# Windowed attention with local convolution, then a top-two expert feed-forward layer

A Trainium2 kernel in raw Bass, and a series of changes to it. Each change is traced through the code, then its result is given.

The first phase runs `body(g)` on the four compute engines over sixteen groups of four token tiles: scores, softmax, value products and output projection, with a residual and statistics in `x1` and `st`. Eight batches of two groups then normalise tokens, take gate logits, choose two experts and give each token a place in one of 28 expert-pair classes in `rows_hbm`. The second phase runs 91 blocks: PE transposes rows in `rows_t`, `ffn1` and `ffn2` apply the two experts of a block, ACT applies Gelu, the vector engine's `combine` weights the two results, and Pool scatters them to `out`. Blocks 20 to 47 read `wrec` directly, while the others read weights copied into the ring `wcur` according to two tables built on the chip. Semaphores alone order the engines; `hold` is a PE matmul into `banks[1]` whose result nobody uses.

## The inputs

The reference program's inputs, by name, type and shape:

~~~text
x: float32 [32, 16, 16, 64]
L0_conv_w_q: float32 [1, 1, 64, 256]
L0_conv_w_k: float32 [1, 1, 64, 256]
L0_conv_w_v: float32 [1, 1, 64, 256]
L0_conv_w_local: float32 [3, 3, 256, 256]
L0_conv_b_local: float32 [256]
L0_conv_w_out: float32 [1, 1, 256, 64]
L0_conv_b_out: float32 [64]
L0_ffn_Wg: float32 [64, 8]
L0_ffn_bg: float32 [8]
L0_ffn_W1: float32 [8, 64, 256]
L0_ffn_b1: float32 [8, 256]
L0_ffn_W2: float32 [8, 256, 64]
L0_ffn_b2: float32 [8, 64]
~~~

## The kernel

This version passes the check below. Parts that the changes do not touch are left out, as marked.

~~~python
import itertools
import numpy as np
import concourse.bass as bass
from concourse import mybir
from contextlib import ExitStack
F32 = mybir.dt.float32
F16 = mybir.dt.float16
U32 = mybir.dt.uint32
ACT = mybir.ActivationFunctionType
ALU = mybir.AluOpType
AX = mybir.AxisListType
B, HI, WI, C = 32, 16, 16, 64
HEADS, DK, WSZ = 8, 32, 8
HC = HEADS * DK
E, HID = 8, 256
P = 128
WT = WSZ * WSZ
NT = B * HI * WI // P
TG = 4
NG = NT // TG
GT = TG * P
IG = GT // (HI * WI)
PAIRS = HEADS // 2
TAPS = 9
PADW = WI + 4
PADH = HI + 2
KH = HID // P
BT = 2 * TG
CLS = E * (E - 1) // 2
CAP = NT * P
DYN = NT - 1
BLOCKS = CLS + DYN
NOROW = NT * P
ROW = 2 * C + 4
# ... lines 35 to 37 left out
REC = R_B2 + C // 2
SLOTS = 22
REACH = 6
LANES = 16
GANG = 4
EPS_C, EPS_T = 1e-6, 1e-5
SCALE = DK ** -0.5
XS = 16.0
WS = 16.0
def at(g, per, extra):
    return g * per + extra
def sh(g, d):
    return g + d
def real(g):
    return 0 <= g < NG
def is_step(g, s):
    return g == s
def tile(g, u):
    return sh(g, u // TG), u % TG
def idx(g, per, extra=0):
    return at(g, per, extra)
def wait(eng, sem, value):
    if value > 0:
        eng.wait_ge(sem, value)
def steps(body, first, last):
    for s in range(first, last + 1):
        body(s)
TP = (TAPS + 1) // 2
QT = NT // 4
LOADS = (0, QT // 2, QT, 2 * QT, 3 * QT, NT)
LAST = NG + 3
BATCH = [(2 * b, 2) for b in range(NG // 2)]
NB = len(BATCH)
LATE = NG // 2 - 3
SHARED = NG // 2 - 2
def stats_slot(b):
    return 4 * (BATCH[b][0] + BATCH[b][1] + 1) + 2
STEADY = dict(norm=(1, 2, 3), halves=(4, 5, 6, 7), low=(6, 8), turned=9, xs=10, gate=10, gate_out=11, logits=11, top=(12, 12),
              index=(13, 13), classes=(13, 14), tanh=15, ranks=15, ranks_out=15, weights=16, place=17,
              send=(18, 19, 20, 21, 22, 23, 24, 25))
PLANS = {b: STEADY for b in range(3)}
# ... lines 79 to 87 left out
def parts(b, step, g, u):
    slots = PLANS[b].get(step, ())
    return [k for k, slot in enumerate(slots if isinstance(slots, tuple) else (slots,)) if stats_slot(b) + slot == 4 * g + u]
def due(step, g, u):
    return [(b, k) for b in range(NB) for k in parts(b, step, g, u)]
EARLY = 5
FIRST = TG * (BATCH[EARLY][0] + BATCH[EARLY][1]) - CLS
REST = DYN - FIRST
HEAD = 7
TABLE = FIRST + 5
def full_of(j):
    if j < FIRST:
        return j
    return j - CLS if j >= FIRST + CLS else None
def block_of(d):
    return d if d < FIRST else d + CLS
PAIR_OF = list(itertools.combinations(range(E), 2))
def groups(b):
    return range(BATCH[b][0], BATCH[b][0] + BATCH[b][1])
def tiles_of(b):
    return range(TG * BATCH[b][0], TG * (BATCH[b][0] + BATCH[b][1]))
def program(nc, x, w_q, w_k, w_v, w_local, b_local, w_out, b_out, wg, bg, w1, b2, w2b1, cst, cst16, rows_hbm, out):
    ctx = ExitStack()
    with ctx:
        def sb(name, shape, dt=F32):
            return ctx.enter_context(nc.sbuf_tensor(name, shape, dt))
        def sem(name):
            return ctx.enter_context(nc.semaphore(name))
# ... lines 116 to 211 left out
        def records(flat, first, count):
            return [flat[:, first + k * 2 * REC:first + (k + 1) * 2 * REC].rearrange("p (x r) -> p x r", x=2) for k in range(count)]
# ... lines 214 to 225 left out
        RING = len(wcur)
        SENT_FROM = RING - 10
        banks = [ctx.enter_context(nc.psum_tensor(f"bank{i}", [P, 512], F32)) for i in range(8)]
# ... lines 229 to 342 left out
        def rt_bank(b):
            return turn[XT] if b < LATE else turn[XSWAP]
        def gate_words(b):
            return rt_bank(b)[:, 0:TG * BATCH[b][1] * 2 * E]
        def rank_words(b):
            return turn[X16][:, 2 * P:2 * P + (TG * BATCH[b][1] + 1) * CLS]
# ... lines 349 to 353 left out
        def half(bank):
            return bank[:, 0:256].bitcast(F16)
        def weights_of(j):
            if full_of(j) is None:
                lo, hi = PAIR_OF[j - FIRST]
                return wrec[:, lo:hi + 1:hi - lo]
            return wcur[full_of(j) % RING]
        def values_of(eng, words, most):
            _, values = nc.values_load_multi_w_load_instructions(
                words, engines=[eng.engine], min_val=0, max_val=most,
                skip_runtime_bounds_check_because="the table is written on the chip from counts that lie in this range")
            return values
        @block.sync
        def _(sp):
            def load_x(k):
                tiles = slice(LOADS[k], LOADS[k + 1])
                sp.dma_start(x_sb[:, tiles, :], x_tiles[:, tiles, :]).then_inc(x_in[k], 16)
# ... lines 371 to 414 left out
        def _(pool):
# ... lines 416 to 451 left out
                def of_tile(a):
                    return a[:, bass.ds(idx(g, TG), TG)].unsqueeze(2).broadcast_to([P, TG, C])
# ... lines 454 to 463 left out
            def link(ins):
                pool_n[0] += 1
                ins.then_inc(ln2_step, 1)
            def linked():
                pool.wait_ge(ln2_step, pool_n[0])
# ... lines 469 to 510 left out
            def send(b, k):
# ... lines 512 to 518 left out
                nc.gpsimd.indirect_dma_start(out=rows_hbm, out_offset=bass.IndirectOffsetOnAxis(ap=posu[:, t:t + 1], axis=0),
                                             in_=rowb[:, t], in_offset=None, bounds_check=CLS * CAP - 1,
                                             oob_is_err=False).then_inc(sent[int(b > EARLY)], 16)
            def body(g):
                nn = sh(g, 2)
                for u in range(TG):
# ... lines 525 to 535 left out
                    if real(t):
# ... lines 537 to 540 left out
                        for k in range(2):
                            ins = nc.gpsimd.tensor_tensor(
                                pn[:, v % 2, :].rearrange("p (a y k c) -> p a k y c", a=PAIRS, k=2, c=WSZ)[:, :, k],
                                pe_[:, v % 2].rearrange("p (a k) (y c) -> p a k y c", k=2, c=WSZ)[:, :, k],
                                rs[:, v % 2, k::2].unsqueeze(2).unsqueeze(3).broadcast_to([P, PAIRS, WSZ, WSZ]), ALU.mult)
                        ins.then_inc(pn_ready, 1)
                        if real(nn):
                            normalise(nn, u)
            steps(body, 0, LAST)
            for j in range(BLOCKS):
# ... lines 551 to 557 left out
                nc.gpsimd.indirect_dma_start(out=out, out_offset=bass.IndirectOffsetOnAxis(ap=idx_j, axis=0),
                                             in_=ob[:, j % LANES], in_offset=None, bounds_check=NT * P - 1,
                                             oob_is_err=False).then_inc(stored[j % LANES], 16)
            for k in range(LANES):
                pool.wait_ge(stored[k], 16 * len(range(k, BLOCKS, LANES)))
        @block.scalar
        def _(act):
            act.dma_start(wo_h[:], w_out[0, 0].rearrange("(h d) o -> d h o", d=DK)).then_inc(wout_in, 16)
            act.dma_start(wo_sb[:], w_out[0, 0].rearrange("(k i) o -> i k o", i=P)).then_inc(wout_in, 16)
            act.dma_start(cst_sb[:], cst).then_inc(cst_in, 16)
            act.dma_start(seq16[:], cst16).then_inc(cst_in, 16)
            act.wait_ge(wT_done, 1)
            nc.scalar.copy(wqT[:], banks[0][0:DK, :].rearrange("p (h c) -> p h c", h=HEADS)
                           .unsqueeze(2).broadcast_to([DK, HEADS, 2, C])).then_inc(qk_ready, 1)
            act.wait_ge(wT_done, 2)
            nc.scalar.copy(wvTh[:], banks[2][0:DK, :].rearrange("p (h c) -> p h c", h=HEADS)).then_inc(v_ready, 1)
            nc.scalar.copy(wvT[:], banks[3][:, 0:2 * C].rearrange("p (k c) -> p k c", k=2)).then_inc(v_ready, 1)
            act.wait_ge(sq_in, 1)
            nc.scalar.sqrt(vb[:, 0:QT // 2], va[:, 0:QT // 2]).then_inc(sq_done, 1)
            def token_halves(b, k):
                tiles = tiles_of(b)
                wait(act, ln2_ready, b + 1)
                for t in tiles[2 * k:2 * k + 2]:
# ... lines 581 to 587 left out
                    if t % TG == TG - 1:
                        ins.then_inc(high2_ready, 1)
            def second_xs(b):
                n = TG * BATCH[b][1]
                wait(act, xt2_done, b + 1)
                wait(act, gate_done, b)
                nc.scalar.copy(xs2[:, 0:n * P], rt_bank(b)[:].bitcast(F16)[:, 0:n * P]).then_inc(xs2_ready, 1)
            def gate_out(b):
                n = TG * BATCH[b][1]
# ... lines 597 to 609 left out
            def conv_weights_out(u):
# ... lines 611 to 624 left out
                if u == 3:
                    act.wait_ge(cw_done, 1)
                    nc.scalar.mul(cv32[:, 8 * C:], banks[3][0:C, 0:C], WS).then_inc(cw_ready, 1)
                    act.wait_ge(cw_done, 2)
                    nc.scalar.mul(cv32[:, 0:8 * C], banks[4][0:C, :], WS).then_inc(cw_ready, 1)
            def body(g):
                nxt = sh(g, 1)
                for u in range(TG):
# ... lines 633 to 659 left out
                    if real(t):
                        wait(act, sub_ready, at(t, TG, v + 1))
                        wait(act, pn_ready, at(t, TG, v - 1))
                        wait(act, sum_ready, at(t, TG, v - 1))
# ... lines 664 to 673 left out
                    if real(t):
                        wait(act, z_done, at(t, TG, v + 1))
                        wait(act, att_done, at(t, 1, -1))
                        nc.scalar.copy(zs[:, t % 2, v], zb[:].rearrange("p (a b) -> p a b", a=PAIRS)).then_inc(z_ready, 1)
                    if is_step(g, -1) and u == 3:
# ... lines 679 to 683 left out
                    if is_step(g, 3):
# ... lines 685 to 687 left out
                        if u == 3:
                            nc.scalar.copy(rec16[:, :, 2 * R_B2:2 * REC], b2s).then_inc(w1_high, 1)
                    prv = sh(g, -1)
                    if u == TG - 1 and real(prv):
                        wait(act, att_done, at(prv, 1, 1))
                        wait(act, yt_done, at(prv, 1, -1))
                        nc.scalar.activation(ys[:, prv % 2, :], attb[:], ACT.Identity, scale=1.0 / (XS * WS), bias=ybias[:, 0:1]).then_inc(y_ready, 1)
# ... lines 695 to 719 left out
            def rows_t(j):
                wait(act, xt3_done, j + 1)
                wait(act, hid_done, 2 * (j - 2))
                nc.scalar.copy(xtt[:, j % 3], half(xtb[j % 2])[:, 0:P]).then_inc(xt3_ready, 1)
            rows_t(0)
            rows_t(1)
            for j in range(BLOCKS):
                wait(act, ffn2_done, j - 1)
                for q in range(4):
                    if q == 2 and j + 2 < BLOCKS:
# ... lines 730 to 732 left out
                    nc.scalar.activation(hh[:, j % 2, q], hidb[j % 2][x][:, k * P:(k + 1) * P], ACT.Gelu, scale=1.0 / (XS * WS),
                                         bias=weights_of(j)[:, x, R_B1 + k:R_B1 + k + 1]).then_inc(gelu_ready, 1)
        @block.vector
        def _(dve):
            n = [0]
            def link(ins):
                n[0] += 1
                ins.then_inc(dve_step, 1)
                dve.wait_ge(dve_step, n[0])
            rn = [0]
            def rstep(ins):
                rn[0] += 1
                ins.then_inc(route_step, 1)
                return rn[0]
            def rlink(ins):
                dve.wait_ge(route_step, rstep(ins))
            def variance(eps, lo, hi):
                me, qe, mo, qo = (st[:, lo:hi, k] for k in (1, 2, 4, 5))
# ... lines 751 to 759 left out
            def rsqrt(count, lo, hi):
                r, a, b_, v = (t[:, lo:hi] for t in (rstd, va, vb, vc))
                dve.wait_ge(sq_done, count)
                link(nc.vector.reciprocal(r, b_))
                link(nc.vector.tensor_tensor(b_, r, r, ALU.mult))
                link(nc.vector.tensor_tensor(a, b_, v, ALU.mult))
                link(nc.vector.tensor_scalar(a, a, -0.5 * XS, 1.5 * XS, ALU.mult, ALU.add))
                nc.vector.tensor_tensor(r, r, a, ALU.mult).then_inc(rstd_ready, 1)
                dve.wait_ge(rstd_ready, count)
# ... lines 769 to 780 left out
            dve.wait_ge(wT_done, 1)
            nc.vector.tensor_copy(wkT[:], banks[1][0:DK, :].rearrange("p (h c) -> p h c", h=HEADS)).then_inc(qk_ready, 1)
            statistics(0, QT // 2)
            dve.wait_ge(stats1_ready, QT // 2)
            variance(EPS_C, 0, QT // 2)
            rsqrt(1, 0, QT // 2)
            def normalise(g, src, hb):
                b = g % 2
                for v in range(TG):
                    ins = nc.vector.tensor_scalar(xn[:, b, v], src[:, idx(g, TG, v), :], mean[:, bass.ds(idx(g, TG, v), 1)],
                                                  rstd[:, bass.ds(idx(g, TG, v), 1)], ALU.subtract, ALU.mult)
                ins.then_inc(half_ready, 1)
                wait(dve, half_ready, at(g, 2, hb + 1))
                nc.vector.tensor_copy(hl[:, b, :, 0, :], xn[:, b]).then_inc(half_ready, 1)
# ... lines 795 to 797 left out
            def gate_logits(b):
                n = TG * BATCH[b][1]
                gl = gx[:, b % 2, 0:n]
                wait(dve, gate_out_ready, b + 1)
                rlink(nc.vector.scalar_tensor_tensor(lg[:, 0:n], gl[:, :, 0], 1.0 / (XS * WS),
                                                     bg_sb[:].unsqueeze(1).broadcast_to([P, n, E]), ALU.mult, ALU.add))
                nc.vector.scalar_tensor_tensor(lg[:, 0:n], gl[:, :, 1], 1.0 / (XS * WS), lg[:, 0:n], ALU.mult, ALU.add).then_inc(lg_ready, 1)
# ... lines 805 to 809 left out
            def top_index(b, k):
# ... lines 811 to 813 left out
                rstep(ins)
            def classes(b, part):
                n = TG * BATCH[b][1]
                one, two = (first2[:, k, 0:n] for k in range(2))
                low, high = (pair[:, k, 0:n] for k in range(2))
                fall, tied, signed = (gs[:, k, 0:n] for k in range(3))
                c0, c1, c2 = (cid[:, k, 0:n] for k in range(3))
                if part == 0:
                    dve.wait_ge(route_step, rn[0])
                    rstep(nc.vector.tensor_copy(first2[:, :, 0:n].rearrange("p k t -> p t k"), topi[:, 0:n, 0:2]))
                    rlink(nc.vector.tensor_tensor(fall, top[:, 0:n, 1], top[:, 0:n, 0], ALU.subtract))
                    rstep(nc.vector.tensor_tensor(tied, one, two, ALU.subtract))
                    rstep(nc.vector.tensor_tensor(low, one, two, ALU.min))
                    rstep(nc.vector.tensor_tensor(high, one, two, ALU.max))
                if part == 1:
                    dve.wait_ge(route_step, rn[0])
                    rstep(nc.vector.scalar_tensor_tensor(tied, tied, 0.0, fall, ALU.is_gt, ALU.mult))
                    rlink(nc.vector.tensor_scalar(c0, low, -1.0, 2.0 * E - 3.0, ALU.mult, ALU.add))
                    wait(dve, tanh_ready, b)
                    nc.vector.scalar_tensor_tensor(signed, tied, 2.0, fall, ALU.mult, ALU.subtract).then_inc(gap_ready, 1)
                    rlink(nc.vector.tensor_tensor(c1, c0, low, ALU.mult))
                    rlink(nc.vector.scalar_tensor_tensor(c2, c1, 0.5, high, ALU.mult, ALU.add))
                    if b == 0:
                        dve.wait_ge(cst_in, 32)
                    wait(dve, rank_done, b)
                    if b > 0 and BATCH[b][1] < BATCH[b - 1][1]:
                        rlink(nc.vector.memset(oh[:, n], 0.0))
                    nc.vector.tensor_tensor(oh[:, 0:n], c2.unsqueeze(2).broadcast_to([P, n, CLS]),
                                            cst_sb[:, 0].unsqueeze(1).broadcast_to([P, n, CLS]), ALU.is_equal).then_inc(class_ready, 1)
            def weights(b):
                n = TG * BATCH[b][1]
                tiles = slice(tiles_of(b)[0], tiles_of(b)[-1] + 1)
                wait(dve, tanh_ready, b + 1)
                rstep(nc.vector.tensor_scalar(rowb[:, tiles, 2 * C], th[:, 0:n], 0.5, 0.5, ALU.mult, ALU.add))
                nc.vector.tensor_scalar(rowb[:, tiles, 2 * C + 1], th[:, 0:n], -0.5, 0.5, ALU.mult, ALU.add).then_inc(weights_ready, 1)
            def positions(b):
                n = TG * BATCH[b][1]
                tiles = slice(tiles_of(b)[0], tiles_of(b)[-1] + 1)
                wait(dve, rank_ready, b + 1)
                if b == 0:
                    rstep(nc.vector.tensor_copy(cnt[:], cst_sb[:, 1]))
                dve.wait_ge(route_step, rn[0])
                rlink(nc.vector.tensor_tensor(pr_[:, 0:n], rk[:, 0:n], cnt[:].unsqueeze(1).broadcast_to([P, n, CLS]), ALU.add))
                rstep(nc.vector.tensor_tensor(cnt[:], cnt[:], rk[:, n], ALU.add))
                rlink(nc.vector.tensor_tensor(pr_[:, 0:n], pr_[:, 0:n], oh[:, 0:n], ALU.mult))
                rlink(nc.vector.reduce_sum(pos[:, 0:n], pr_[:, 0:n], axis=AX.X))
                nc.vector.tensor_copy(posu[:, tiles], pos[:, 0:n]).then_inc(pos_ready, 1)
            def token_norm(b, part):
                n = TG * BATCH[b][1]
                lo, hi = tiles_of(b)[0], tiles_of(b)[-1] + 1
# ... lines 864 to 874 left out
                if part == 1:
                    wait(dve, power_out, b - SHARED + 1)
                    wait(dve, ln2_ready, b)
                    rlink(nc.vector.tensor_tensor(a, r, r, ALU.mult))
# ... lines 879 to 899 left out
            def last_blocks():
                dve.wait_ge(route_step, rn[0])
                nc.vector.scalar_tensor_tensor(lastu[:], cnt[0:1], float(-P), base[0:1], ALU.add, ALU.max).then_inc(last_ready, 1)
            def full_blocks(part):
                count_full(part)
                scan_full(full[:])
                pick_class()
                place_blocks()
                split_full(part)
            def count_full(part):
                rstep(nc.vector.tensor_copy(tbl[:, 0:2], cst_sb[:, 2:4]))
                rlink(nc.vector.tensor_tensor(tbl[:, 3], cnt[:], base, ALU.subtract))
# ... lines 912 to 929 left out
            def place_blocks():
# ... lines 931 to 934 left out
                rlink(nc.vector.scalar_tensor_tensor(tb[:, 2:3], tcol[:, 0:1], float(CAP), tcol[:, 3:4], ALU.mult, ALU.add))
                nc.vector.memset(tb[:, 3:4], 0.0).then_inc(tb_ready, 1)
            def split_full(part):
                if part == 0:
                    rlink(nc.vector.tensor_tensor(took[:], full[:], tbl[:, 4], ALU.subtract))
                    rlink(nc.vector.tensor_scalar(took[:], took[:], float(FIRST), 0.0, ALU.add, ALU.max))
                    rlink(nc.vector.tensor_tensor(took[:], took[:], full[:], ALU.min))
                else:
                    rstep(nc.vector.tensor_scalar(tbl[:, 4], full[:], float(P), float(P), ALU.mult, ALU.add))
                    rlink(nc.vector.tensor_scalar(tbl[:, 5], full[:], 0.0, None, ALU.is_gt))
                    rlink(nc.vector.tensor_tensor(tbl[:, 4], tbl[:, 4], tbl[:, 3], ALU.subtract))
                    rlink(nc.vector.tensor_tensor(tbl[:, 4], tbl[:, 4], tbl[:, 5], ALU.mult))
                    rlink(nc.vector.tensor_scalar(past[:], tbl[:, 4], jcol, float(NOROW), ALU.is_gt, ALU.mult))
            def read_table(part):
                if part == 0:
                    dve.wait_ge(tb_done, 1)
                bank, first, n = (banks[5], 0, FIRST) if part == 0 else (outb[1], 2 * P, REST)
                nc.vector.tensor_copy(tbu[:, part * FIRST:part * FIRST + n], bank[0:3, first:first + n]).then_inc(table_ready, 1)
                dve.wait_ge(table_ready, part + 1)
            experts = [None, None]
            def take_weights(d, x):
                if x == 0:
                    since = d - FIRST if d >= FIRST else d
                    if since % GANG == 0:
                        end = min(d + GANG, FIRST if d < FIRST else DYN)
                        experts[0], experts[1] = (values_of(dve, tbu[k:k + 1, d:end], E - 1) for k in range(2))
                    if d >= RING:
                        dve.wait_ge(ffn2_done, block_of(d - RING) + 1)
                    if d == SENT_FROM:
                        dve.wait_ge(sent[0], 16 * (FIRST + CLS))
                        dve.wait_ge(sent[1], 16 * (NT - FIRST - CLS))
                since = d - FIRST if d >= FIRST else d
                ins = nc.vector.tensor_copy(wcur[d % RING][:, x:x + 1], wrec[:, bass.ds(experts[x][since % GANG], 1)])
                if x == 1:
                    ins.then_inc(wcur_ready, 1)
            def body(g):
                nxt, prv2, nn = sh(g, 1), sh(g, -2), sh(g, 2)
                if is_step(g, -1):
                    split_g()
                    dve.wait_ge(wvo_done, 1)
                    nc.vector.tensor_scalar(wvo[:], banks[0][:, 0:PAIRS * C].rearrange("p (a c) -> p a c", a=PAIRS),
                                            WS, None, ALU.mult).then_inc(wvo_ready, 1)
                if is_step(g, 3):
                    dve.wait_ge(ffn_in, 16 * 4)
# ... lines 979 to 982 left out
                for u in range(TG):
                    t, v = tile(g, u)
                    if real(t):
# ... lines 986 to 990 left out
                        nc.vector.tensor_tensor(sc[:, v % 2], src, mx[:, v % 2].unsqueeze(2).broadcast_to([P, HEADS, WT]),
                                                ALU.subtract).then_inc(sub_ready, 1)
                    t, v = tile(g, u - 1)
                    if real(t):
# ... lines 995 to 1009 left out
                    if u == 2 and real(prv2):
                        src = turn[YT][:].rearrange("p (t k c) -> p t k c", t=TG, k=2)
                        b = prv2 % 2
                        wait(dve, yt_done, at(prv2, 1, 1))
                        xs = x_sb[:, bass.ds(idx(prv2, TG), TG), :]
                        xd = x1[:, bass.ds(idx(prv2, TG), TG), :]
                        nc.vector.tensor_tensor(tmp[:, b], src[:, :, 0], xs, ALU.add).then_inc(x1_ready, 1)
                        wait(dve, x1_ready, at(prv2, 2, 1))
                        nc.vector.tensor_tensor(xd, src[:, :, 1], tmp[:, b], ALU.add).then_inc(x1_ready, 1)
                        wait(dve, x1_ready, at(prv2, 2, 2))
                        for v in range(TG):
                            ins = nc.vector.bn_stats(st[:, idx(prv2, TG, v), :], x1[:, idx(prv2, TG, v), :])
                        ins.then_inc(stats2_ready, 1)
                    if is_step(g, 0) and u == 0:
                        link(nc.vector.memset(ybias[:], 0.0))
                        dve.wait_ge(ybias_done, 1)
                        dve.wait_ge(cols_ready, 1)
                        nc.vector.tensor_tensor(ybias[0:C, :], banks[1][0:C, 256:257], cols[0:C, 2:3], ALU.add).then_inc(ybias_ready, 1)
                    if u == 0 and real(g):
                        wait(dve, z_done, at(g, TG, -TG))
# ... lines 1030 to 1036 left out
                    if is_step(g, -1) and u == 3:
                        dve.wait_ge(cols_done, 1)
                        nc.vector.tensor_copy(cols[:], banks[1][:, 0:3]).then_inc(cols_ready, 1)
                    if is_step(g, 0) and u == 3:
                        dve.wait_ge(cw_ready, 2)
# ... lines 1042 to 1045 left out
                    if is_step(g, 3):
                        dve.wait_ge(w1_high, u + 1)
                        nc.vector.scalar_tensor_tensor(rec16[:, 2 * u:2 * u + 2, HID:2 * HID], w1s[:, 2 * u:2 * u + 2], WS,
                                                       rec16[:, 2 * u:2 * u + 2, 0:HID], ALU.mult, ALU.subtract).then_inc(w1_ready, 1)
                        if u == 3:
                            dve.wait_ge(w1_high, 5)
                            low = rec16[32:C, :, 2 * R_B2:2 * REC]
                            nc.vector.tensor_tensor(low, b2s[32:C], low, ALU.subtract).then_inc(w1_ready, 1)
                    if is_step(g, -1) and u == 1:
                        statistics(QT // 2, QT)
# ... lines 1056 to 1061 left out
                    if is_step(g, 2) and u == 0:
                        dve.wait_ge(stats1_ready, NT)
                        variance(EPS_C, QT, NT)
                    if is_step(g, 2) and u == 2:
                        rsqrt(3, QT, NT)
                    for b in range(NB):
# ... lines 1068 to 1070 left out
                        if b >= LATE:
                            for k in parts(b, "halves", g, u):
                                plain_halves(b, k)
                            for k in parts(b, "low", g, u):
                                low_half(groups(b)[k])
                        for k in parts(b, "logits", g, u):
                            gate_logits(b)
                        for k in parts(b, "top", g, u):
                            top_two(b, k)
                        for k in parts(b, "index", g, u):
                            top_index(b, k)
                        for k in parts(b, "classes", g, u):
                            classes(b, k)
                        for k in parts(b, "weights", g, u):
                            weights(b)
                            if b == SHARED:
                                dve.wait_ge(att_done, NG)
                                dve.wait_ge(w1_ready, TG + 1)
                            if b >= SHARED:
                                for d in range(2 * (b - SHARED), 2 * (b - SHARED) + 2):
                                    take_weights(d, 0)
                                    take_weights(d, 1)
                        for k in parts(b, "place", g, u):
                            positions(b)
                        if b == SHARED + 1 and parts(b, "norm", g, u) == [0]:
                            full_blocks(0)
                        if b == SHARED and parts(b, "logits", g, u):
                            read_table(0)
                    if u == 3 and real(nn) and g < 0:
                        normalise(nn, x_sb, 0)
                    if is_step(g, -1) and u == 3:
                        rsqrt(2, QT // 2, QT)
            steps(body, -2, LAST)
            last_blocks()
            def combine(j):
                row = xr[:, j % SLOTS]
                wait(dve, ffn2_done, j + 1)
                wait(dve, stored[j % LANES], 16 * (j // LANES))
                nc.vector.scalar_tensor_tensor(ob[:, j % LANES], outb[j % 2][:, 0:C], row[:, 2 * C:2 * C + 1], row[:, C:2 * C],
                                               ALU.mult, ALU.add).then_inc(comb_step, 1)
                dve.wait_ge(comb_step, j + 1)
                nc.vector.scalar_tensor_tensor(ob[:, j % LANES], outb[j % 2][:, C:2 * C], row[:, 2 * C + 1:2 * C + 2], ob[:, j % LANES],
                                               ALU.mult, ALU.add).then_inc(comb_ready, 1)
            def mask(k):
                j = FIRST + k
                dve.wait_ge(row_in[j % SLOTS], 16 * (j // SLOTS + 1))
                nc.vector.scalar_tensor_tensor(oidx[:, k:k + 1], xr[:, j % SLOTS, 2 * C + 2:2 * C + 3].bitcast(U32), 2 * NOROW - 1,
                                               past[:, k:k + 1], ALU.bitwise_and, ALU.bitwise_or).then_inc(masked, 1)
            taken = 8
            while taken < 2 * HEAD:
                take_weights(taken // 2, taken % 2)
                taken += 1
            for j in range(BLOCKS):
                combine(j)
                if j == FIRST - 8:
                    count_full(1)
                if j == FIRST - 4:
                    split_full(1)
                    dve.wait_ge(route_step, rn[0])
                if j == TABLE - 4:
                    scan_full(tbl[:, 8])
                if j == TABLE - 3:
                    pick_class()
                if j == TABLE - 2:
                    place_blocks()
# ... lines 1136 to 1144 left out
        def _(pe):
# ... lines 1146 to 1170 left out
            def conv_weights(u):
# ... lines 1172 to 1184 left out
                for j in range(3):
                    if (j == 0 and u == 1) or (j > 0 and u == 2):
                        pe.wait_ge(vl_ready, min(j + 2, 3))
                        if j == 2:
                            pe.wait_ge(vlT_ready, 1)
# ... lines 1190 to 1212 left out
            def window_read(g):
                for b in range(LATE):
                    if 4 * g - 1 <= stats_slot(b) + PLANS[b]["turned"] <= 4 * g + 2:
                        wait(pe, xs2_ready, b + 1)
                    if 4 * g - 1 <= stats_slot(b) + PLANS[b]["gate"] <= 4 * g + 2:
                        wait(pe, gate_out_ready, b + 1)
            def hold(n):
                for _ in range(n):
                    nc.tensor.matmul(banks[1][:], ident16[:], rec16[:, 0:2, 0:HID], start=True, stop=True)
            def second_xt(b, g):
                wait(pe, norm2_ready, groups(b)[-1] + 1)
                if b < LATE:
                    if real(sh(g, -2)):
                        wait(pe, x1_ready, at(sh(g, -2), 2, 2))
                else:
                    wait(pe, btx_ready, 2 * NG)
                    wait(pe, gate_out_ready, b)
                for v, t in enumerate(tiles_of(b)):
                    last = nc.tensor.transpose(rt_bank(b)[:].bitcast(F16)[:, v * P:(v + 1) * P], row16[:, t, 0:2 * C], ident16[:])
                last.then_inc(xt2_done, 1)
            def gate_logits(b, g, u):
                n = TG * BATCH[b][1]
                wait(pe, xs2_ready, b + 1)
                if b < LATE and real(sh(g, -2)):
                    wait(pe, x1_ready, at(sh(g, -2), 2, 2 if u == 3 else 0))
                if b == 0:
                    pe.wait_ge(gatew_ready, 2)
                for v in range(n):
                    last = nc.tensor.matmul(gate_words(b)[:, v * 2 * E:(v + 1) * 2 * E], xs2[:, v * P:(v + 1) * P],
                                            wg_hl[:].rearrange("p k e -> p (k e)"), start=True, stop=True)
                last.then_inc(gate_done, 1)
            def ranks(b, g):
                n = TG * BATCH[b][1]
                wait(pe, class_ready, b + 1)
                wait(pe, rank_ready, b)
                wait(pe, a_ready, min(at(sh(g, 1), PAIRS, 0), PAIRS * NG))
                if b == 0:
                    pe.wait_ge(cst_in, 32)
                out_ = rank_words(b)
                src = oh[:].rearrange("p t k -> p (t k)")
                nc.tensor.matmul(out_, seq16[:, 0], src[:, 0:(n + 1) * CLS], start=True, stop=False)
                for d in range(1, n + 1):
                    last = nc.tensor.matmul(out_[:, d * CLS:], seq16[:, 1], src[:, 0:(n + 1 - d) * CLS], start=False, stop=(d == n))
                last.then_inc(rank_done, 1)
            def body(g):
                nxt, prv, prv2 = sh(g, 1), sh(g, -1), sh(g, -2)
                for u in range(TG):
                    t, v = tile(g, u)
                    if real(t):
                        b = t % 2
                        if v == 0:
                            wait(pe, a_ready, at(t, PAIRS, PAIRS))
                            wait(pe, bd_ready, at(t, 2, 2))
                        wait(pe, sub_ready, at(t, TG, v - 1))
                        if is_step(t, 0) and v == 1:
                            pe.wait_ge(ybias_ready, 1)
# ... lines 1269 to 1302 left out
                    if u == 2:
# ... lines 1304 to 1308 left out
                            do_a(nxt, 0)
                            for b, k in due("ranks", g, 1):
                                wait(pe, rank_ready, b + 1)
                            do_a(nxt, 1)
                        if real(prv2):
                            if real(nxt):
                                wait(pe, bd_ready, at(nxt, 2, 2))
                            else:
                                wait(pe, bd_ready, 2 * NG)
                                wait(pe, x1_ready, at(prv2, 2, 0))
                            window_read(g)
                            wait(pe, y_ready, at(prv2, 1, 1))
                            for k in range(TG):
                                last = nc.tensor.transpose(turn[YT][:, k * P:(k + 1) * P], ys[:, prv2 % 2, k * P:(k + 1) * P], ident[:])
                            last.then_inc(yt_done, 1)
                            if is_step(prv2, NG - 1):
                                pe.wait_ge(sub_ready, NT)
                                pe.wait_ge(w1_ready, TG)
                                hold(8)
                    if u == 3:
                        if real(nxt):
                            wait(pe, a_ready, at(nxt, PAIRS, 1))
                            do_a(nxt, 2)
                            wait(pe, a_ready, at(nxt, PAIRS, 2))
                            do_a(nxt, 3)
                        if real(prv):
                            wait(pe, z_ready, at(prv, TG, TG))
                            for k in range(2):
                                for hf in range(2):
                                    pr = 2 * hf + k
                                    last = nc.tensor.matmul(attb[hf * C:(hf + 1) * C, :], wvo[:, pr], zs[:, prv % 2, :, pr, :],
                                                            start=False, stop=(k == 1), skip_group_check=True)
                            last.then_inc(att_done, 1)
                    if is_step(g, -1) and u == 3:
                        pe.wait_ge(rows_in, 16 * 3)
                        nc.tensor.transpose(banks[1][:, 0:3], rows[:], ident[0:3, 0:3]).then_inc(cols_done, 1)
                    if is_step(g, 0):
                        if u == 0:
# ... lines 1347 to 1364 left out
                        wait(pe, z_ready, at(t, TG, v))
                        zo = zb[:].rearrange("p (a y n c) -> p a y n c", a=PAIRS, y=WSZ, n=2)
                        for w in range(2):
                            last = nc.tensor.matmul(zo[:, :, :, w, :], bt[:, t % 2, 2 * v + w],
                                                    pt[:, v % 2, :, w * WT:(w + 1) * WT], start=True, stop=True)
                        last.then_inc(z_done, 1)
                    if u == 1 and real(nxt):
                        wait(pe, xsp_ready, at(nxt, 1, 1))
                        if real(sh(g, -3)):
                            wait(pe, x1_ready, at(sh(g, -3), 2, 2))
                        window_read(g)
                        nc.tensor.matmul(turn[XT][:], both16[:].rearrange("p k c -> p (k c)"), xsp[:, nb, :, 1:1 + HI, 2:2 + WI],
                                         start=True, stop=True).then_inc(xt_done, 1)
                    for b, k in due("turned", g, u):
                        second_xt(b, g)
                        if b == SHARED + 1:
                            hold(8)
                    for b, k in due("gate", g, u):
                        gate_logits(b, g, u)
                        if b == SHARED:
                            hold(4)
                            pe.wait_ge(tb_ready, 1)
                            nc.tensor.transpose(banks[5][0:3, 0:FIRST], tb[0:FIRST, 0:3], ident[0:FIRST, 0:FIRST]).then_inc(tb_done, 1)
                            hold(24)
                        if b == SHARED + 1:
                            hold(24)
                    for b, k in due("ranks", g, u):
                        if b > 3:
                            ranks(b, g)
            steps(body, -1, LAST)
            pe.wait_ge(rank_ready, NB)
            def rows_t(j):
                wait(pe, row_in[j % SLOTS], 16 * (j // SLOTS + 1))
                wait(pe, xt3_ready, j - 1)
                nc.tensor.transpose(half(xtb[j % 2])[:, 0:P], xr[:, j % SLOTS, 0:C].bitcast(F16), ident16[:]).then_inc(xt3_done, 1)
            def ffn1(j):
                wait(pe, xt3_ready, j + 1)
                if full_of(j) is not None:
                    pe.wait_ge(wcur_ready, full_of(j) + 1)
                if j == 0:
                    pe.wait_ge(table_ready, 1)
                wait(pe, gelu_ready, 4 * (j - 1))
                for q in range(4):
                    x, k = q // 2, q % 2
                    for h in range(2):
                        w1c = weights_of(j)[:, x, 0:R_W2].bitcast(F16)[:, h * HID + k * P:h * HID + (k + 1) * P]
                        last = nc.tensor.matmul(hidb[j % 2][x][:, k * P:(k + 1) * P], w1c, xtt[:, j % 3], start=(h == 0), stop=(h == 1))
                    if k == 1:
                        last.then_inc(hid_done, 1)
            def ffn2(j):
                wait(pe, comb_ready, j - 1)
                if j == TABLE + 2:
                    pe.wait_ge(table_ready, 2)
                o = outb[j % 2][:, 0:2 * C]
                nc.tensor.matmul(o, seq16[:, 1], weights_of(j)[:, :, R_B2:REC].bitcast(F16), start=True, stop=False, skip_group_check=True)
                for q in range(4):
                    x, k = q // 2, q % 2
                    wait(pe, gelu_ready, 4 * j + q + 1)
                    last = nc.tensor.matmul(o[:, x * C:(x + 1) * C], hh[:, j % 2, q], weights_of(j)[:, x, R_W2 + k * C:R_W2 + (k + 1) * C],
                                            start=False, stop=(k == 1), skip_group_check=True)
                if j == TABLE:
                    pe.wait_ge(tb_ready, 2)
                    last = nc.tensor.transpose(outb[1][0:3, 2 * P:2 * P + REST], tb[0:REST, 0:3], ident[0:REST, 0:REST])
                last.then_inc(ffn2_done, 1)
            rows_t(0)
            rows_t(1)
            for j in range(BLOCKS + 1):
                if j < BLOCKS:
                    ffn1(j)
                if j + 2 < BLOCKS:
                    rows_t(j + 2)
                if j > 0:
                    ffn2(j - 1)
_INS = ['x', 'L0_conv_w_q', 'L0_conv_w_k', 'L0_conv_w_v', 'L0_conv_w_local', 'L0_conv_b_local', 'L0_conv_w_out',
        'L0_conv_b_out', 'L0_ffn_Wg', 'L0_ffn_bg', 'L0_ffn_W1']
def kernel(**inputs):
    import concourse.bacc as bacc
    from concourse.bass_utils import run_bass_kernel_spmd
    nc = bacc.Bacc("TRN2", target_bir_lowering=False, num_devices=1)
    laid = {name: np.ascontiguousarray(inputs[name]) for name in _INS}
    laid['x'] = laid['x'].reshape(B * HI * WI, C)
    b2 = np.zeros((P, E, C), np.float32)
    b2[0] = b2[32] = inputs['L0_ffn_b2']
    laid['b2'] = b2
    laid['w2b1'] = np.concatenate([np.asarray(inputs['L0_ffn_W2']).reshape(E, KH, P, C).transpose(2, 0, 1, 3).reshape(P, E, KH * C),
                                   np.asarray(inputs['L0_ffn_b1']).reshape(E, KH, P).transpose(2, 0, 1)], axis=2)
    lo, hi = np.triu_indices(E, 1)
    cst = np.zeros((P, 6, CLS), np.float32)
    cst[:, 0] = np.arange(1, CLS + 1)
    cst[:, 1] = np.arange(CLS) * CAP
    cst[:, 2], cst[:, 3] = lo, hi
    cst[:, 4] = np.arange(P)[:, None]
    cst[:, 5] = np.arange(CLS)
    laid['cst'] = cst
    laid['cst16'] = np.stack([np.triu(np.ones((P, P)), 1), np.ones((P, P))], axis=1).astype(np.float16)
    arrays, args = {}, []
    for name, a in laid.items():
        a = np.ascontiguousarray(a)
        arrays[f"in_{name}"] = a
        args.append(nc.dram_tensor(f"in_{name}", a.shape, mybir.dt.from_np(a.dtype), kind="ExternalInput").ap())
    args.append(nc.dram_tensor("rows_hbm", ((CLS + 1) * CAP, ROW), F32, kind="Internal").ap())
    args.append(nc.dram_tensor("out", (B * HI * WI, C), F32, kind="ExternalOutput").ap())
    program(nc, *args)
    r = run_bass_kernel_spmd(nc, [arrays], core_ids=[0])
    return r.results[0]["out"].reshape(B, HI, WI, C)
~~~

## The check

Each version is built for the chip and then run in the instruction-level simulator with its race detector on. The run must end, and the outputs must be finite and agree with the reference within bounds. A version can fail by a data race (a PSUM bank conflict among them), a semaphore race, a deadlock, NaN or inf, wrong values, a read of memory that it has not written, or a refusal by the build. The simulator fills memory that was never written with NaN and refuses most reads of bytes that still belong to an earlier tile.

## Change 1, to the kernel above

~~~diff
--- before.py
+++ after.py
@@ -948,7 +948,7 @@
             def read_table(part):
                 if part == 0:
                     dve.wait_ge(tb_done, 1)
-                bank, first, n = (banks[5], 0, FIRST) if part == 0 else (outb[1], 2 * P, REST)
+                bank, first, n = (banks[5], 0, FIRST) if part == 0 else (outb[1], 3 * P, REST)
                 nc.vector.tensor_copy(tbu[:, part * FIRST:part * FIRST + n], bank[0:3, first:first + n]).then_inc(table_ready, 1)
                 dve.wait_ge(table_ready, part + 1)
             experts = [None, None]
@@ -1109,7 +1109,7 @@
                 nc.vector.scalar_tensor_tensor(ob[:, j % LANES], outb[j % 2][:, 0:C], row[:, 2 * C:2 * C + 1], row[:, C:2 * C],
                                                ALU.mult, ALU.add).then_inc(comb_step, 1)
                 dve.wait_ge(comb_step, j + 1)
-                nc.vector.scalar_tensor_tensor(ob[:, j % LANES], outb[j % 2][:, C:2 * C], row[:, 2 * C + 1:2 * C + 2], ob[:, j % LANES],
+                nc.vector.scalar_tensor_tensor(ob[:, j % LANES], outb[j % 2][:, 3 * C:4 * C], row[:, 2 * C + 1:2 * C + 2], ob[:, j % LANES],
                                                ALU.mult, ALU.add).then_inc(comb_ready, 1)
             def mask(k):
                 j = FIRST + k
@@ -1321,10 +1321,6 @@
                             for k in range(TG):
                                 last = nc.tensor.transpose(turn[YT][:, k * P:(k + 1) * P], ys[:, prv2 % 2, k * P:(k + 1) * P], ident[:])
                             last.then_inc(yt_done, 1)
-                            if is_step(prv2, NG - 1):
-                                pe.wait_ge(sub_ready, NT)
-                                pe.wait_ge(w1_ready, TG)
-                                hold(8)
                     if u == 3:
                         if real(nxt):
                             wait(pe, a_ready, at(nxt, PAIRS, 1))
@@ -1377,17 +1373,11 @@
                                          start=True, stop=True).then_inc(xt_done, 1)
                     for b, k in due("turned", g, u):
                         second_xt(b, g)
-                        if b == SHARED + 1:
-                            hold(8)
                     for b, k in due("gate", g, u):
                         gate_logits(b, g, u)
                         if b == SHARED:
-                            hold(4)
                             pe.wait_ge(tb_ready, 1)
                             nc.tensor.transpose(banks[5][0:3, 0:FIRST], tb[0:FIRST, 0:3], ident[0:FIRST, 0:FIRST]).then_inc(tb_done, 1)
-                            hold(24)
-                        if b == SHARED + 1:
-                            hold(24)
                     for b, k in due("ranks", g, u):
                         if b > 3:
                             ranks(b, g)
@@ -1415,16 +1405,17 @@
                 wait(pe, comb_ready, j - 1)
                 if j == TABLE + 2:
                     pe.wait_ge(table_ready, 2)
-                o = outb[j % 2][:, 0:2 * C]
-                nc.tensor.matmul(o, seq16[:, 1], weights_of(j)[:, :, R_B2:REC].bitcast(F16), start=True, stop=False, skip_group_check=True)
+                o = outb[j % 2][:, 0:4 * C]
                 for q in range(4):
                     x, k = q // 2, q % 2
                     wait(pe, gelu_ready, 4 * j + q + 1)
-                    last = nc.tensor.matmul(o[:, x * C:(x + 1) * C], hh[:, j % 2, q], weights_of(j)[:, x, R_W2 + k * C:R_W2 + (k + 1) * C],
-                                            start=False, stop=(k == 1), skip_group_check=True)
+                    nc.tensor.matmul(o[:, 2 * x * C:2 * (x + 1) * C], hh[:, j % 2, q], weights_of(j)[:, :, R_W2 + k * C:R_W2 + (k + 1) * C],
+                                     start=(q == 0), stop=False, skip_group_check=True)
+                last = nc.tensor.matmul(o.rearrange("p (a c) -> p a c", a=4)[:, 0:4:3], seq16[:, 1], weights_of(j)[:, :, R_B2:REC].bitcast(F16),
+                                        start=False, stop=True, skip_group_check=True)
                 if j == TABLE:
                     pe.wait_ge(tb_ready, 2)
-                    last = nc.tensor.transpose(outb[1][0:3, 2 * P:2 * P + REST], tb[0:REST, 0:3], ident[0:REST, 0:REST])
+                    last = nc.tensor.transpose(outb[1][0:3, 3 * P:3 * P + REST], tb[0:REST, 0:3], ident[0:REST, 0:REST])
                 last.then_inc(ffn2_done, 1)
             rows_t(0)
             rows_t(1)
~~~

In `ffn2`, each `hh` slice now multiplies both experts' `W2` columns into a 4*C-wide output, the bias is added last to blocks 0 and 3, the second table moves to `3 * P`, and the `hold` calls go. Two things are to be checked: whether the `q == 2` matmul, with `start` false, finds its columns' written bits clear, and whether `combine` and `read_table` read the columns PE fills.

`ffn2(j)` issues its five matmuls on `outb[j % 2]` with no other PE write between them. The one at `q == 0` has `start` true. The Trainium skill (PSUM — Partial Sum Buffer) states that this clears the written bits of the whole 2 KiB bank on the written quadrants, here all 128 partitions. `q` 0 and 1 fill columns 0 to 127. At `q == 2` the bits of columns 128 to 255 are clear, so block j-2's leftovers are overwritten, and `q == 3` adds.

The bias goes to `[:, 0:4:3]`, columns 0 to 63 and 192 to 255, whose bits are set, so it adds. Block 0 is expert 0's own product and block 3 expert 1's; `combine` reads `0:C` and `3 * C:4 * C` after `ffn2_done` reaches j+1, and `ffn2(j)` writes the bank only after `comb_ready` j-1, given by `combine(j-2)`.

At `j == TABLE`, 25, the transpose writes columns 384 to 426 of `outb[1]`, clear of 0 to 255. `read_table` copies 43 columns from `3 * P`, and `ffn2(27)` waits for `table_ready` 2. The waits that go with `hold` are covered: `ffn1(0)` waits for `wcur_ready` 1, given after `dve.wait_ge(w1_ready, TG + 1)`, and `x1_ready` 30, which PE awaits just before, comes after all 64 `sub_ready` in the vector engine's queue.

Verdict: it passes the check.

Result: the version passed the check.

## Change 2, on top of change 1

~~~diff
--- before.py
+++ after.py
@@ -1321,6 +1321,10 @@
                             for k in range(TG):
                                 last = nc.tensor.transpose(turn[YT][:, k * P:(k + 1) * P], ys[:, prv2 % 2, k * P:(k + 1) * P], ident[:])
                             last.then_inc(yt_done, 1)
+                            if is_step(prv2, NG - 1):
+                                pe.wait_ge(sub_ready, NT)
+                                pe.wait_ge(w1_ready, TG)
+                                hold(8)
                     if u == 3:
                         if real(nxt):
                             wait(pe, a_ready, at(nxt, PAIRS, 1))
@@ -1373,11 +1377,17 @@
                                          start=True, stop=True).then_inc(xt_done, 1)
                     for b, k in due("turned", g, u):
                         second_xt(b, g)
+                        if b == SHARED + 1:
+                            hold(8)
                     for b, k in due("gate", g, u):
                         gate_logits(b, g, u)
                         if b == SHARED:
+                            hold(4)
                             pe.wait_ge(tb_ready, 1)
                             nc.tensor.transpose(banks[5][0:3, 0:FIRST], tb[0:FIRST, 0:3], ident[0:FIRST, 0:FIRST]).then_inc(tb_done, 1)
+                            hold(24)
+                        if b == SHARED + 1:
+                            hold(24)
                     for b, k in due("ranks", g, u):
                         if b > 3:
                             ranks(b, g)
@@ -1410,7 +1420,7 @@
                     x, k = q // 2, q % 2
                     wait(pe, gelu_ready, 4 * j + q + 1)
                     nc.tensor.matmul(o[:, 2 * x * C:2 * (x + 1) * C], hh[:, j % 2, q], weights_of(j)[:, :, R_W2 + k * C:R_W2 + (k + 1) * C],
-                                     start=(q == 0), stop=False, skip_group_check=True)
+                                     start=(k == 0), stop=False, skip_group_check=True)
                 last = nc.tensor.matmul(o.rearrange("p (a c) -> p a c", a=4)[:, 0:4:3], seq16[:, 1], weights_of(j)[:, :, R_B2:REC].bitcast(F16),
                                         start=False, stop=True, skip_group_check=True)
                 if j == TABLE:
~~~

The change restores the `hold` calls with their waits, and in `ffn2` sets `start` on the first matmul of each expert instead of on the first of the block. Two things are to be checked: whether block 0 of `o` keeps its written bits until the bias matmul adds to it, and whether each `hold` writes `banks[1]` only when no live data remains there.

In `ffn2`, `start=(k == 0)` is true at `q == 0` and at `q == 2`. `q` 0 and 1 sum the first expert into columns 0 to 127 of `outb[j % 2]` and leave those bits set. `q == 2` writes columns 128 to 255, yet its `start` clears the written bits of the entire 2 KiB bank on all four quadrants, as the Trainium skill (PSUM — Partial Sum Buffer) states; the data of columns 0 to 127 stays with its bits clear. `q == 3` adds in its own columns.

The bias matmul has `start=False` and addresses blocks 0 and 3. Block 3's bits are set, so it adds there. Block 0's are clear, so it overwrites the finished sum of columns 0 to 63 with the bias alone.

The first `hold` follows `pe.wait_ge(sub_ready, NT)`, and the printed reads of `banks[1]`, for `wkT`, `cols` and `ybias`, end by step 0, so it costs no data. `combine` then multiplies `outb[j % 2][:, 0:C]` by the first expert's weight: in every block that expert contributes only its bias.

Verdict: it gives wrong values.

Result: the version gave wrong values.

~~~text
output 0 (32, 16, 16, 64): relative error 2.710e-01 (under 2e-2 is asked for); farthest at (9, 11, 3, 48): 5.584024429321289 for 13.623781204223633
~~~

## Change 3, to the kernel above

~~~diff
--- before.py
+++ after.py
@@ -1083,13 +1083,6 @@
                             classes(b, k)
                         for k in parts(b, "weights", g, u):
                             weights(b)
-                            if b == SHARED:
-                                dve.wait_ge(att_done, NG)
-                                dve.wait_ge(w1_ready, TG + 1)
-                            if b >= SHARED:
-                                for d in range(2 * (b - SHARED), 2 * (b - SHARED) + 2):
-                                    take_weights(d, 0)
-                                    take_weights(d, 1)
                         for k in parts(b, "place", g, u):
                             positions(b)
                         if b == SHARED + 1 and parts(b, "norm", g, u) == [0]:
@@ -1102,6 +1095,25 @@
                         rsqrt(2, QT // 2, QT)
             steps(body, -2, LAST)
             last_blocks()
+            full_blocks(1)
+            dve.wait_ge(w1_ready, TG + 1)
+            dve.wait_ge(att_done, NG)
+            experts = [None, None]
+            def take_weights(d, x):
+                if x == 0:
+                    since = d - FIRST if d >= FIRST else d
+                    if since % GANG == 0:
+                        end = min(d + GANG, FIRST if d < FIRST else DYN)
+                        experts[0], experts[1] = (values_of(dve, tbu[k:k + 1, d:end], E - 1) for k in range(2))
+                    if d >= RING:
+                        dve.wait_ge(ffn2_done, block_of(d - RING) + 1)
+                    if d == SENT_FROM:
+                        dve.wait_ge(sent[0], 16 * (FIRST + CLS))
+                        dve.wait_ge(sent[1], 16 * (NT - FIRST - CLS))
+                since = d - FIRST if d >= FIRST else d
+                ins = nc.vector.tensor_copy(wcur[d % RING][:, x:x + 1], wrec[:, bass.ds(experts[x][since % GANG], 1)])
+                if x == 1:
+                    ins.then_inc(wcur_ready, 1)
             def combine(j):
                 row = xr[:, j % SLOTS]
                 wait(dve, ffn2_done, j + 1)
@@ -1116,8 +1128,8 @@
                 dve.wait_ge(row_in[j % SLOTS], 16 * (j // SLOTS + 1))
                 nc.vector.scalar_tensor_tensor(oidx[:, k:k + 1], xr[:, j % SLOTS, 2 * C + 2:2 * C + 3].bitcast(U32), 2 * NOROW - 1,
                                                past[:, k:k + 1], ALU.bitwise_and, ALU.bitwise_or).then_inc(masked, 1)
-            taken = 8
-            while taken < 2 * HEAD:
+            taken = 0
+            while taken < 8:
                 take_weights(taken // 2, taken % 2)
                 taken += 1
             for j in range(BLOCKS):
~~~

The change moves the first `take_weights` calls from `body` to after the steps, adds a `full_blocks(1)` call there, and preloads four blocks instead of seven. Two things are to be checked: whether `tb_ready` at 2 still tells PE in `ffn2(TABLE)` that `tb` holds its final second table, and whether the preloaded `wcur` blocks let PE reach the `ffn2_done` counts that `combine` awaits.

`place_blocks` writes `tb` and ends with `nc.vector.memset(tb[:, 3:4], 0.0).then_inc(tb_ready, 1)`. `full_blocks(0)` in `body` makes the count 1. The added `full_blocks(1)` calls `place_blocks` too, so the count is 2 before the first `combine`. The table for `ffn2(TABLE)` is still built by the call at `j == TABLE - 2`, after `combine(23)`, and that raises the count to 3.

PE's `ffn2(25)` waits for `comb_ready` 24, raised by the last instruction of `combine(23)`, and for `tb_ready` 2, already reached. Block 25 is a class block and its `ffn1` waits for no `wcur_ready`. So PE is ordered behind `combine(23)` and no further, while `nc.vector.scalar_tensor_tensor(tb[:, 2:3], ...)` of the third `place_blocks` comes after it. The transpose of `tb[0:REST, 0:3]` reads words that this instruction may still be writing.

The four preloaded blocks cover `ffn1(0)` to `ffn1(3)`; `ffn2_done` 3 needs `ffn1(3)`, so the first three combines are served. The unordered pair on `tb` is a data race.

Verdict: it fails with a data race.

Result: the version failed with a data race.

~~~text
RaceCondition: Single-core race (core 0)
READ(tb) without proper synchronization with prior op WRITE(tb) which is DVE instruction #1061, but this READ is only synchronized with DVE instructions through #1056.
Prior Instruction I-6724 : DVE TensorScalarPtr wait:S[route_step]>=268 out=[dt.float32@tb_set+2:[[8, 128], [1, 1]]] in=[dt.float32@tcol_set:[[4, 128], [1, 1]], 8192, dt.float32@tcol_set+3:[[4, 128], [1, 1]]] op0=AluOpType.mult reverse0=False op1=AluOpType.add reverse1=False apply_transpose=False is_tensor_scalar_addr=False is_scalar_tensor_tensor=True is_tensor_tensor_scan=False negate_second_output=False  update:S[route_step]++1
[cut]
~~~

## Change 4, to the kernel above

~~~diff
--- before.py
+++ after.py
@@ -1413,7 +1413,7 @@
                         last.then_inc(hid_done, 1)
             def ffn2(j):
                 wait(pe, comb_ready, j - 1)
-                if j == TABLE + 2:
+                if j == 1:
                     pe.wait_ge(table_ready, 2)
                 o = outb[j % 2][:, 0:2 * C]
                 nc.tensor.matmul(o, seq16[:, 1], weights_of(j)[:, :, R_B2:REC].bitcast(F16), start=True, stop=False, skip_group_check=True)
@@ -1422,9 +1422,6 @@
                     wait(pe, gelu_ready, 4 * j + q + 1)
                     last = nc.tensor.matmul(o[:, x * C:(x + 1) * C], hh[:, j % 2, q], weights_of(j)[:, x, R_W2 + k * C:R_W2 + (k + 1) * C],
                                             start=False, stop=(k == 1), skip_group_check=True)
-                if j == TABLE:
-                    pe.wait_ge(tb_ready, 2)
-                    last = nc.tensor.transpose(outb[1][0:3, 2 * P:2 * P + REST], tb[0:REST, 0:3], ident[0:REST, 0:REST])
                 last.then_inc(ffn2_done, 1)
             rows_t(0)
             rows_t(1)
@@ -1435,6 +1432,9 @@
                     rows_t(j + 2)
                 if j > 0:
                     ffn2(j - 1)
+                if j == 1:
+                    pe.wait_ge(tb_ready, 2)
+                    nc.tensor.transpose(outb[1][0:3, 2 * P:2 * P + REST], tb[0:REST, 0:3], ident[0:REST, 0:REST]).then_inc(tb_done, 1)
 _INS = ['x', 'L0_conv_w_q', 'L0_conv_w_k', 'L0_conv_w_v', 'L0_conv_w_local', 'L0_conv_b_local', 'L0_conv_w_out',
         'L0_conv_b_out', 'L0_ffn_Wg', 'L0_ffn_bg', 'L0_ffn_W1']
 def kernel(**inputs):
~~~

The change moves the second table's transpose from `ffn2(TABLE)` to just after `ffn2(0)`, signalled by `tb_done`, and moves the `table_ready` wait to `ffn2(1)`. Two things are to be checked: whether the vector engine can raise `tb_ready` and `table_ready` to 2 without `ffn2_done` counts that PE gives only later, and whether `read_table(1)` is ordered after the transpose into `outb[1]`.

`tb_ready` is raised only at the end of `place_blocks`. `full_blocks(0)` in `body` gives the first count; the second comes from the call at `j == TABLE - 2`, which is 23, after `combine(23)` in the vector engine's queue. PE now executes `pe.wait_ge(tb_ready, 2)` in its loop at `j == 1`, directly after `ffn2(0)`. At that point `ffn2_done` stands at 1.

The vector engine finishes `combine(0)` on that count. `combine(1)` waits for `ffn2_done` 2, which `ffn2(1)` gives in PE's pass `j == 2`, behind the `tb_ready` wait. PE needs `tb_ready` 2 from beyond `combine(23)`; the vector engine needs `ffn2_done` 2 from beyond PE's wait. The circle closes at counts 1 and 1.

A second fault lies behind it: `ffn2(1)` waits for `table_ready` 2, which depends on the same second table, but it stands later in PE's queue and is not reached. In `read_table` only `part == 0` waits on `tb_done`, so the new second count orders nothing there. Both engines park before `read_table(1)` is reached: a deadlock.

Verdict: it deadlocks.

Result: the version deadlocked.

~~~text
DeadlockException: Deadlock detected!
simulate(): machine quiescent with 11 timeline(s) still parked — deadlock:
  Core 0: PE waits for DVE, DVE waits for PE.
  Core 0: PE is stuck at I-10489 (Matmult, kernel.py:1437): tb_ready (Sem194) is 1 and must be >= 2. DVE I-6682 (Memset, kernel.py:936) would add 1, but comes 138 instructions after I-6309, where DVE is stuck.
  Core 0: DVE is stuck at I-6309 (TensorScalarPtr, kernel.py:1109): ffn2_done (Sem228) is 1 and must be >= 2. PE I-10513 (Matmult, kernel.py:1423) would add 1, but comes 16 instructions after I-10489, where PE is stuck; 89 more instructions would add to it.
[cut]
~~~
